# A change to a kernel

A Trainium2 kernel in Tile for eight cores. Each change is traced through the code before it is run; then its result is given, and at the end why.

## The inputs

From the reference program:

~~~python
kernel_name = 'mk_adaln_d1_jaxref_r8_ba7110'
~~~

The reference program's inputs, by name, type and shape, before any split over the cores:

~~~text
L0_attn_x: bfloat16 [1, 2048, 128]
L0_attn_w_qkv: bfloat16 [128, 16, 192]
L0_attn_w_out: bfloat16 [16, 64, 128]
L0_ffn_Wr: bfloat16 [8, 128]
L0_ffn_br: bfloat16 [8]
L0_ffn_W1: bfloat16 [8, 512, 128]
L0_ffn_b1: bfloat16 [8, 512]
L0_ffn_W2: bfloat16 [8, 128, 512]
L0_ffn_b2: bfloat16 [8, 128]
L0_c: bfloat16 [1, 128]
L0_wmod: bfloat16 [128, 768]
~~~

## The kernel

This version passes the check below. Lines that stand in the diff are not repeated here, as marked.

~~~python
# ... lines 1 to 3 stand in the diff
F32 = mybir.dt.float32
# ... lines 5 to 16 stand in the diff
        "L0_ffn_W2": (SHARD8, None, None),
    }
def kernel(tc, ins, outs):
    nc = tc.nc
    x = ins["L0_attn_x"]
    wqkv = ins["L0_attn_w_qkv"]
    wout = ins["L0_attn_w_out"]
    Wr, br = ins["L0_ffn_Wr"], ins["L0_ffn_br"]
# ... lines 25 to 31 stand in the diff
        tc.sbuf_pool(name="probs", bufs=4) as pp,
# ... lines 33 to 57 stand in the diff
        nc.sync.dma_start(out=w1n[:], in_=W1[0].rearrange("(c p) d -> p c d", p=128))
        w2n = cp.tile([128, 512], BF, name="w2n")
        nc.sync.dma_start(out=w2n[:], in_=W2[0])
        wo = cp.tile([128, 8, 128], BF, name="wo")
        nc.sync.dma_start(out=wo[:], in_=wout.rearrange("(r h) d e -> (h d) r e", h=2))
        b1n = cp.tile([32, 128], BF, name="b1n")
        nc.sync.dma_start(out=b1n[:], in_=b1.rearrange("e (c p) -> (e c) p", p=128))
        wrn = cp.tile([8, 128], BF, name="wrn")
        nc.sync.dma_start(out=wrn[:], in_=Wr[:, :])
        brn = cp.tile([1, 8], BF, name="brn")
# ... lines 68 to 315 stand in the diff
~~~

## The check

Each version is built for the chip and then run in the instruction-level simulator with its race detector on. The run must end, and the outputs must be finite and agree with the reference within bounds. A version can fail by a data race, a semaphore race, a deadlock, NaN or inf, wrong values, a read of memory that it has not written, or a refusal by the build. The simulator fills memory that was never written with NaN and refuses most reads of bytes that still belong to an earlier tile. Tile gives a tile its slot at its first write; tiles of one tag take their slots in the order in which the code first writes them, while other ready work may be reordered; a deadlock over slots is found when the kernel is built.

## Change 1, to the kernel above

~~~diff
--- before.py
+++ after.py
@@ -1,3 +1,4 @@
+from collections import deque
 import concourse.bass as bass
 import concourse.tile as tile
 from concourse import mybir
@@ -5,12 +6,16 @@
 BF = mybir.dt.bfloat16
 ALU = mybir.AluOpType
 ACT = mybir.ActivationFunctionType
+AX = mybir.AxisListType
+ET = mybir.EngineType
 GROUPS = [list(range(8))]
 SHARD8 = ("core_a", "core_b", "hbm")
 T = 2048
 CH = 512
 NCH = T // CH
 EPS = 1e-5
+QCHUNKS = [(0, 512), (512, 512), (1024, 512), (1536, 512)]
+PIECES = [(0, 1024), (1024, 1024)]
 def input_shard_spec():
     return {
         "L0_ffn_W1": (SHARD8, None, None),
@@ -25,7 +30,7 @@
     W1, b1, W2, b2 = ins["L0_ffn_W1"], ins["L0_ffn_b1"], ins["L0_ffn_W2"], ins["L0_ffn_b2"]
     c_in, wmod = ins["L0_c"], ins["L0_wmod"]
     out = outs[0]
-    PIECES = [(0, 1024), (1024, 1024)]
+    NP = len(PIECES)
     with (
         tc.sbuf_pool(name="const", bufs=1) as cp,
         tc.sbuf_pool(name="work", bufs=2) as wp,
@@ -33,25 +38,22 @@
         tc.psum_pool(name="psS", bufs=2) as psS,
         tc.psum_pool(name="psO", bufs=1) as psO,
         tc.psum_pool(name="psM", bufs=2) as psM,
+        tc.manual_schedule(engines={ET.PE, ET.DVE, ET.Activation, ET.Pool, ET.SP}),
     ):
+        nc.scalar.preload_act_table_set("natural_log_exp_and_others")
         wall = cp.tile([128, 8, 1024], BF, name="wall")
         orecv = [cp.tile([128, 8, n // 8], BF, name=f"orecv{i}") for i, (_, n) in enumerate(PIECES)]
         yrecv = [cp.tile([n // 8, 8, 128], BF, name=f"yrecv{i}") for i, (_, n) in enumerate(PIECES)]
-        pid_sp = nc.sync.partition_id()
-        xs = []
-        for c in range(NCH):
-            t = cp.tile([128, 4, 128], BF, name=f"xs{c}")
-            xs.append(t)
+        xs = [cp.tile([128, 4, 128], BF, name=f"xs{c}") for c in range(NCH)]
         xv = x[0].rearrange("(c p t) e -> c p t e", c=NCH, p=128)
+        cT = cp.tile([128, 1], BF, name="cT")
+        wm = cp.tile([128, 768], BF, name="wm")
+        wqn = cp.tile([128, 2, 3, 64], BF, name="wqn")
         nc.sync.dma_start(out=xs[0][:], in_=xv[0])
-        cT = cp.tile([128, 1], BF, name="cT")
         nc.scalar.dma_start(out=cT[:], in_=c_in.rearrange("o p -> p o"))
-        wm = cp.tile([128, 768], BF, name="wm")
-        nc.scalar.dma_start(out=wm[:], in_=wmod[:, :])
-        wqn = cp.tile([128, 2, 3, 64], BF, name="wqn")
-        nc.sync.dma_start(out=wqn[:].rearrange("e h s d -> e h (s d)"), in_=wqkv[:, bass.ds(pid_sp * 2, 2), :])
-        wq = cp.tile([128, 3, 2, 64], BF, name="wq")
-        nc.vector.tensor_copy(wq[:].rearrange("e s h d -> e h s d"), wqn[:])
+        nc.sync.dma_start(out=wm[:], in_=wmod[:, :])
+        pid_act = nc.scalar.partition_id()
+        nc.scalar.dma_start(out=wqn[:].rearrange("e h s d -> e h (s d)"), in_=wqkv[:, bass.ds(pid_act * 2, 2), :])
         for c in range(1, NCH):
             nc.sync.dma_start(out=xs[c][:], in_=xv[c])
         w1n = cp.tile([128, 4, 128], BF, name="w1n")
@@ -68,248 +70,409 @@
         nc.sync.dma_start(out=brn[:], in_=br[:].unsqueeze(0))
         b2n = cp.tile([1, 8, 128], BF, name="b2n")
         nc.sync.dma_start(out=b2n[:], in_=b2[:, :].unsqueeze(0))
+        pid_sp = nc.sync.partition_id()
         xown = []
         for i, (t0, n) in enumerate(PIECES):
             t = cp.tile([n // 8, 128], BF, name=f"xown{i}")
             nc.sync.dma_start(out=t[:], in_=x[0, bass.ds(pid_sp * (n // 8) + t0, n // 8), :])
             xown.append(t)
+        epsc = cp.tile([128, 1], F32, name="epsc")
+        nc.vector.memset(epsc[:], EPS)
+        mhalf = cp.tile([128, 4], F32, name="mhalf")
+        nc.vector.memset(mhalf[:], -0.5)
         identf = cp.tile([128, 128], F32, name="identf")
         nc.gpsimd.memset(identf[:], 1.0)
         nc.gpsimd.affine_select(out=identf[:], in_=identf[:], compare_op=ALU.is_equal, fill=0.0,
                                 base=0, pattern=[[1, 128]], channel_multiplier=-1)
         ident = cp.tile([128, 128], BF, name="ident")
-        nc.vector.tensor_copy(ident[:], identf[:])
+        nc.gpsimd.tensor_copy(ident[:], identf[:])
+        v = cp.tile([128, 16, 2, 65], BF, name="v")
+        nc.gpsimd.memset(v[:, :, :, 64:65], 1.0)
         onesf = cp.tile([128, 128], F32, name="onesf")
-        nc.vector.memset(onesf[:], 1.0)
+        nc.gpsimd.memset(onesf[:], 1.0)
         onerow = cp.tile([128, 128], BF, name="onerow")
-        nc.vector.memset(onerow[:], 0.0)
-        nc.vector.memset(onerow[0:1, :], 1.0)
-        epsc = cp.tile([128, 1], F32, name="epsc")
-        nc.vector.memset(epsc[:], EPS)
+        nc.gpsimd.memset(onerow[:], 0.0)
+        nc.gpsimd.memset(onerow[0:1, :], 1.0)
         desc8 = cp.tile([128, 8], F32, name="desc8")
         for e in range(8):
-            nc.vector.memset(desc8[:, e:e + 1], float(8 - e))
-        sg = cp.tile([128, 1], F32, name="sg")
-        nc.scalar.activation(sg[:], cT[:], ACT.Exp, scale=-1.0)
-        nc.vector.tensor_scalar_add(sg[:], sg[:], 1.0)
-        nc.vector.reciprocal(sg[:], sg[:])
-        sil = cp.tile([128, 1], F32, name="sil")
-        nc.vector.tensor_mul(sil[:], sg[:], cT[:])
-        sil2 = cp.tile([128, 2], BF, name="sil2")
-        nc.vector.tensor_copy(sil2[:, 0:1], sil[:])
-        nc.vector.tensor_sub(sil2[:, 1:2], sil[:], sil2[:, 0:1])
-        psm = psM.tile([128, 6, 2], F32, name="psmod", tag="m")
-        for j in range(6):
-            nc.tensor.matmul(psm[:, j, :], lhsT=wm[:, j * 128:(j + 1) * 128], rhs=sil2[:], start=True, stop=True)
-        mod2 = cp.tile([128, 6, 2], F32, name="mod2")
-        nc.vector.tensor_copy(mod2[:], psm[:])
+            nc.gpsimd.memset(desc8[:, e:e + 1], float(8 - e))
+        b2g = cp.tile([128, 8, 128], BF, name="b2g")
+        nc.gpsimd.memset(b2g[:], 0.0)
+        wq = cp.tile([128, 3, 2, 64], BF, name="wq")
         mod = cp.tile([128, 6], F32, name="mod")
-        nc.vector.tensor_add(mod[:], mod2[:, :, 0], mod2[:, :, 1])
         sc1 = cp.tile([128, 2], F32, name="sc1")
-        nc.vector.tensor_scalar_add(sc1[:], mod[:, 1::3], 1.0)
         gate = cp.tile([128, 2], F32, name="gate")
-        gmag = cp.tile([128, 2], F32, name="gmag")
-        gsgn = cp.tile([128, 2], F32, name="gsgn")
-        nc.vector.scalar_tensor_tensor(out=gmag[:], in0=mod[:, 2::3], scalar=-1.0, in1=mod[:, 2::3], op0=ALU.mult, op1=ALU.max)
-        nc.vector.tensor_scalar_max(gmag[:], gmag[:], 0.25)
-        nc.vector.tensor_scalar(gsgn[:], mod[:, 2::3], 0.0, 2.0, op0=ALU.is_ge, op1=ALU.mult)
-        nc.vector.scalar_tensor_tensor(out=gate[:], in0=gsgn[:], scalar=-1.0, in1=gmag[:], op0=ALU.add, op1=ALU.mult)
+        def modulation():
+            sg = cp.tile([128, 1], F32, name="sg")
+            nc.scalar.activation(sg[:], cT[:], ACT.Exp, scale=-1.0)
+            nc.vector.tensor_scalar_add(sg[:], sg[:], 1.0)
+            nc.vector.reciprocal(sg[:], sg[:])
+            sil = cp.tile([128, 1], F32, name="sil")
+            nc.vector.tensor_mul(sil[:], sg[:], cT[:])
+            sil2 = cp.tile([128, 2], BF, name="sil2")
+            nc.vector.tensor_copy(sil2[:, 0:1], sil[:])
+            nc.vector.tensor_sub(sil2[:, 1:2], sil[:], sil2[:, 0:1])
+            psm = psM.tile([128, 6, 2], F32, name="psmod", tag="m")
+            for j in range(6):
+                nc.tensor.matmul(psm[:, j, :], lhsT=wm[:, j * 128:(j + 1) * 128], rhs=sil2[:], start=True, stop=True)
+            yield
+            mod2 = cp.tile([128, 6, 2], F32, name="mod2")
+            nc.vector.tensor_copy(mod2[:], psm[:])
+            nc.vector.tensor_add(mod[:], mod2[:, :, 0], mod2[:, :, 1])
+            nc.vector.tensor_scalar_add(sc1[:], mod[:, 1::3], 1.0)
+            yield
+            gmag = cp.tile([128, 2], F32, name="gmag")
+            gsgn = cp.tile([128, 2], F32, name="gsgn")
+            nc.vector.scalar_tensor_tensor(out=gmag[:], in0=mod[:, 2::3], scalar=-1.0, in1=mod[:, 2::3],
+                                           op0=ALU.mult, op1=ALU.max)
+            nc.vector.tensor_scalar_max(gmag[:], gmag[:], 0.25)
+            nc.vector.tensor_scalar(gsgn[:], mod[:, 2::3], 0.0, 2.0, op0=ALU.is_ge, op1=ALU.mult)
+            nc.vector.scalar_tensor_tensor(out=gate[:], in0=gsgn[:], scalar=-1.0, in1=gmag[:],
+                                           op0=ALU.add, op1=ALU.mult)
         qT = cp.tile([128, T], BF, name="qT")
         kT = cp.tile([128, T], BF, name="kT")
-        v = cp.tile([128, 16, 2, 65], BF, name="v")
-        nc.vector.memset(v[:, :, :, 64:65], 1.0)
-        def ln_chunk(c):
+        ln = {}
+        def ln_stats(c, on_act):
             st = wp.tile([128, 4, 6], F32, name="st", tag="st")
             mv = wp.tile([128, 4, 2], F32, name="mv", tag="mv")
+            rs = wp.tile([128, 4], F32, name="rs", tag="rs")
             for t in range(4):
                 nc.vector.bn_stats(st[:, t, :], xs[c][:, t, :])
             for t in range(4):
                 nc.vector.bn_aggr(mv[:, t, :], st[:, t, :])
-            rs = wp.tile([128, 4], F32, name="rs", tag="rs")
-            nc.scalar.activation(rs[:], mv[:, :, 1], ACT.Ln, bias=epsc[:])
-            nc.scalar.activation(rs[:], rs[:], ACT.Exp, scale=-0.5)
+            if on_act:
+                nc.scalar.activation(rs[:], mv[:, :, 1], ACT.Ln, bias=epsc[:])
+                nc.scalar.activation(rs[:], rs[:], ACT.Exp, scale=-0.5)
+            else:
+                vr = wp.tile([128, 4], F32, name="vr", tag="vr")
+                nc.vector.tensor_scalar_add(vr[:], mv[:, :, 1], EPS)
+                nc.gpsimd.tensor_tensor(out=rs[:], in0=vr[:], in1=mhalf[:], op=ALU.pow)
+            ln[c] = (mv, rs)
+        def evac(eng, o, i):
+            if eng == "a":
+                nc.scalar.copy(o, i)
+            else:
+                nc.vector.tensor_copy(o, i)
+        def qkv(c, early, engs="vvvv"):
+            mv, rs = ln[c]
             xn = wp.tile([128, 4, 128], BF, name="xn", tag="xn")
+            if early:
+                nm = wp.tile([128, 4], F32, name="nm", tag="nm")
+                nc.vector.scalar_tensor_tensor(out=nm[:], in0=mv[:, :, 0], scalar=-1.0, in1=rs[:], op0=ALU.mult, op1=ALU.mult)
             for t in range(4):
-                nc.vector.tensor_scalar(xn[:, t, :], xs[c][:, t, :], mv[:, t, 0:1], rs[:, t:t + 1],
-                                        op0=ALU.subtract, op1=ALU.mult)
+                if early and t >= 2:
+                    nc.scalar.activation(xn[:, t, :], xs[c][:, t, :], ACT.Identity, bias=nm[:, t:t + 1], scale=rs[:, t:t + 1])
+                else:
+                    nc.vector.tensor_scalar(xn[:, t, :], xs[c][:, t, :], mv[:, t, 0:1], rs[:, t:t + 1],
+                                            op0=ALU.subtract, op1=ALU.mult)
+            yield
             pst = psM.tile([128, 4, 128], BF, name="pst", tag="m")
             for t in range(4):
                 nc.tensor.transpose(pst[:, t, :], xn[:, t, :], ident[:])
+            yield
             hT = wp.tile([128, 512], BF, name="hT", tag="hT")
-            nc.vector.tensor_scalar(hT[:].rearrange("e (p t) -> e t p", t=4), pst[:], sc1[:, 0:1], mod[:, 0:1],
-                                    op0=ALU.mult, op1=ALU.add)
+            ho = hT[:].rearrange("e (p t) -> e t p", t=4)
+            if engs[0] == "a":
+                nc.scalar.activation(ho, pst[:], ACT.Identity, bias=mod[:, 0:1], scale=sc1[:, 0:1])
+            else:
+                nc.vector.tensor_scalar(ho, pst[:], sc1[:, 0:1], mod[:, 0:1], op0=ALU.mult, op1=ALU.add)
+            yield
             cs = slice(c * CH, (c + 1) * CH)
-            for off, dst in ((0, qT), (1, kT)):
+            for w, dst in ((1, kT), (0, qT)):
                 ps = psM.tile([128, 512], F32, name="psqk", tag="m")
-                nc.tensor.matmul(ps[:], lhsT=wq[:, off, :, :].rearrange("e h d -> e (h d)"), rhs=hT[:], start=True, stop=True)
-                nc.vector.tensor_copy(dst[:, cs], ps[:])
+                nc.tensor.matmul(ps[:], lhsT=wq[:, w, :, :].rearrange("e h d -> e (h d)"), rhs=hT[:], start=True, stop=True)
+                evac(engs[1 + w], dst[:, cs], ps[:])
+                yield
             psv = psM.tile([128, 4, 2, 64], F32, name="psv", tag="m")
             for t in range(4):
-                nc.tensor.matmul(psv[:, t, :, :].rearrange("p h d -> p (h d)"), lhsT=hT[:, t * 128:(t + 1) * 128], rhs=wq[:, 2, :, :].rearrange("e h d -> e (h d)"),
-                                 start=True, stop=True)
-            nc.vector.tensor_copy(v[:, c * 4:(c + 1) * 4, :, 0:64], psv[:])
-        rinv = cp.tile([128, 16, 2], F32, name="rinv")
-        oT = cp.tile([128, T], BF, name="oT")
-        def attn_chunk(c):
-            acc = [psO.tile([128, 4, 65], F32, name=f"acc{h}", tag=f"acc{h}") for h in range(2)]
-            units = [[(j, 0, 0, 512)] for j in range(4 * c)]
-            units += [[(4 * c, 0, 0, 512)], [(4 * c + 1, 0, 1, 384)],
-                      [(4 * c + 2, 0, 2, 256), (4 * c + 3, 256, 3, 128)]]
-            first = [True, True]
-            for u in units:
-                s = psS.tile([128, 2, 512], F32, name="s", tag="S")
-                p = pp.tile([128, 2, 512], BF, name="p", tag="p")
-                wtot = sum(w for *_, w in u)
-                for (j, so, t0, w) in u:
-                    for h in range(2):
-                        hs = slice(h * 64, h * 64 + 64)
-                        q0 = c * CH + t0 * 128
-                        nc.tensor.matmul(s[:, h, so:so + w], lhsT=kT[hs, j * 128:(j + 1) * 128],
-                                         rhs=qT[hs, q0:q0 + w], start=True, stop=True)
-                nc.scalar.activation(p[:, :, 0:wtot], s[:, :, 0:wtot], ACT.Exp, scale=0.125)
-                for (j, so, t0, w) in u:
-                    if j >= 4 * c:
-                        nc.gpsimd.affine_select(out=p[:, :, so:so + 128], in_=p[:, :, so:so + 128],
-                                                compare_op=ALU.is_ge, fill=0.0, base=0,
-                                                pattern=[[0, 2], [1, 128]], channel_multiplier=-1)
-                for (j, so, t0, w) in u:
-                    for t in range(t0, 4):
-                        for h in range(2):
-                            o = so + (t - t0) * 128
-                            nc.tensor.matmul(acc[h][:, t, :], lhsT=p[:, h, o:o + 128], rhs=v[:, j, h, :],
-                                             start=first[h], stop=(j == 4 * c + 3), skip_group_check=True)
-                            first[h] = False
-            on = wp.tile([128, 4, 2, 64], BF, name="on", tag="on")
-            for h in range(2):
-                ri = rinv[:, c * 4:(c + 1) * 4, h]
-                nc.vector.reciprocal(ri, acc[h][:, :, 64])
-                nc.vector.tensor_tensor(out=on[:, :, h, :], in0=acc[h][:, :, 0:64],
-                                        in1=ri.unsqueeze(2).to_broadcast([128, 4, 64]), op=ALU.mult)
-            pst = psM.tile([128, 4, 128], BF, name="psto", tag="m")
-            for t in range(4):
-                nc.tensor.transpose(pst[:, t, :], on[:, t, :, :].rearrange("p h d -> p (h d)"), ident[:])
-            nc.vector.tensor_copy(oT[:, c * CH:(c + 1) * CH], pst[:].rearrange("p t q -> p (t q)"))
-        with tc.collective(replica_groups=GROUPS,
-                           shared_outs=[wall[:]] + [t[:] for t in orecv] + [t[:] for t in yrecv],
-                           sems=1 + 2 * len(PIECES)) as cc:
-            ln_chunk(0)
-            wown = cp.tile([128, 1024], BF, name="wown")
-            w2g = cp.tile([128, 512], BF, name="w2g")
+                nc.tensor.matmul(psv[:, t, :, :].rearrange("p h d -> p (h d)"), lhsT=hT[:, t * 128:(t + 1) * 128],
+                                 rhs=wq[:, 2, :, :].rearrange("e h d -> e (h d)"), start=True, stop=True)
+            yield
+            evac(engs[3], v[:, c * 4:(c + 1) * 4, :, 0:64], psv[:])
+        def ln_qkv(c):
+            ln_stats(c, False)
+            yield
+            yield
+            yield from qkv(c, False)
+        wown = cp.tile([128, 1024], BF, name="wown")
+        w2g = cp.tile([128, 512], BF, name="w2g")
+        b1T = cp.tile([128, 32], F32, name="b1T")
+        wrT = cp.tile([128, 8], F32, name="wrT")
+        wog = cp.tile([128, 8, 128], BF, name="wog")
+        brB = cp.tile([128, 8], F32, name="brB")
+        gB = [cp.tile([128, 128], F32, name=f"gB{g}") for g in range(2)]
+        def weights(cc):
             nc.gpsimd.tensor_scalar_mul(w2g[:], w2n[:], gate[:, 1:2])
             psw = psM.tile([128, 4, 128], BF, name="psw1", tag="m")
             for k in range(4):
                 nc.tensor.transpose(psw[:, k, :], w1n[:, k, :], ident[:])
+            yield
             nc.vector.tensor_copy(wown[:, 0:512], psw[:].rearrange("p a b -> p (a b)"))
+            yield
             psw = psM.tile([128, 4, 128], BF, name="psw2", tag="m")
             for k in range(4):
                 nc.tensor.transpose(psw[:, k, :], w2g[:, k * 128:(k + 1) * 128], ident[:])
+            yield
             nc.vector.tensor_copy(wown[:, 512:1024], psw[:].rearrange("p a b -> p (a b)"))
+            yield
             inc = cc.remote_dma_broadcast_einops(wall[:], wown[:], remote_sem=cc.sems[0], repeat="R p f -> S p R f")
             cc.wait_inc(cc.sems[0], inc, acquire=[wall[:]])
+            yield
+        def tables():
+            dgs = []
+            for g in range(2):
+                dg = wp.tile([128, 128], F32, name="dg", tag="dg")
+                nc.vector.tensor_scalar_mul(dg[:], identf[:], gate[:, g:g + 1])
+                dgs.append(dg)
+            yield
+            for g in range(2):
+                psg = psM.tile([128, 128], F32, name="psg", tag="m")
+                nc.tensor.matmul(psg[:], lhsT=onesf[:], rhs=dgs[g][:], start=True, stop=True)
+                yield
+                nc.vector.tensor_copy(gB[g][:], psg[:])
+                yield
+            nc.gpsimd.tensor_tensor(out=wog[:], in0=wo[:], in1=gB[0][:].unsqueeze(1).to_broadcast([128, 8, 128]),
+                                    op=ALU.mult)
             psb = psM.tile([128, 64], BF, name="psb", tag="m")
             nc.tensor.transpose(psb[:, 0:32], b1n[:], ident[0:32, 0:32])
-            b1T = cp.tile([128, 32], F32, name="b1T")
+            yield
             nc.vector.tensor_copy(b1T[:], psb[:, 0:32])
             psb = psM.tile([128, 64], BF, name="psb2", tag="m")
             nc.tensor.transpose(psb[:, 0:8], wrn[:], ident[0:8, 0:8])
-            wrT = cp.tile([128, 8], F32, name="wrT")
+            yield
             nc.vector.tensor_copy(wrT[:], psb[:, 0:8])
-            gB = []
-            for g in range(2):
-                dg = wp.tile([128, 128], F32, name="dg", tag="dg")
-                nc.vector.tensor_scalar_mul(dg[:], identf[:], gate[:, g:g + 1])
-                psg = psM.tile([128, 128], F32, name="psg", tag="m")
-                nc.tensor.matmul(psg[:], lhsT=onesf[:], rhs=dg[:], start=True, stop=True)
-                t = cp.tile([128, 128], F32, name=f"gB{g}")
-                nc.vector.tensor_copy(t[:], psg[:])
-                gB.append(t)
-            wog = cp.tile([128, 8, 128], BF, name="wog")
-            nc.gpsimd.tensor_tensor(out=wog[:], in0=wo[:], in1=gB[0][:].unsqueeze(1).to_broadcast([128, 8, 128]),
-                                    op=ALU.mult)
-            b2g = cp.tile([128, 8, 128], BF, name="b2g")
-            nc.gpsimd.memset(b2g[:], 0.0)
+            brf = cp.tile([1, 8], F32, name="brf")
+            nc.vector.tensor_copy(brf[:], brn[:])
             nc.vector.tensor_tensor(out=b2g[0:1, :, :], in0=b2n[:],
                                     in1=gB[1][0:1, :].unsqueeze(1).to_broadcast([1, 8, 128]), op=ALU.mult)
-            brf = cp.tile([1, 8], F32, name="brf")
-            nc.vector.tensor_copy(brf[:], brn[:])
+            yield
             psr = psM.tile([128, 8], F32, name="psbr", tag="m")
             nc.tensor.matmul(psr[:], lhsT=onesf[0:1, :], rhs=brf[:], start=True, stop=True)
-            brB = cp.tile([128, 8], F32, name="brB")
+            yield
             nc.vector.tensor_copy(brB[:], psr[:])
-            def piece(i, tail):
-                t0, n = PIECES[i]
-                m = n // 8
-                inc = cc.remote_dma_broadcast_einops(
-                    orecv[i][:], oT[:, t0:t0 + n].rearrange("p (s f) -> p s f", s=8),
-                    remote_sem=cc.sems[1 + 2 * i], rearrange="R p S f -> S p R f")
-                cc.wait_inc(cc.sems[1 + 2 * i], inc, acquire=[orecv[i][:]])
-                psx = psM.tile([128, 128], F32, name="psx", tag="m")
-                for r in range(8):
-                    nc.tensor.matmul(psx[0:m, :], lhsT=orecv[i][:, r, :], rhs=wog[:, r, :], start=(r == 0), stop=(r == 7))
-                x2 = wp.tile([128, 128], F32, name="x2", tag="x2")
-                nc.vector.tensor_add(x2[0:m, :], psx[0:m, :], xown[i][:])
-                st = wp.tile([128, 6], F32, name="st2", tag="st2")
-                mv = wp.tile([128, 2], F32, name="mv2", tag="mv2")
-                rs = wp.tile([128, 1], F32, name="rs2", tag="rs2")
-                nc.vector.bn_stats(st[0:m, :], x2[0:m, :])
-                nc.vector.bn_aggr(mv[0:m, :], st[0:m, :])
+        rinv = cp.tile([128, 16, 2], F32, name="rinv")
+        oT = cp.tile([128, T], BF, name="oT")
+        def chunk_units(q0, n):
+            kd = q0 // 128
+            segs = [(kd + i, i, n - 128 * i) for i in range(n // 128)] + [(j, 0, n) for j in range(kd)]
+            units = []
+            while segs:
+                u, used = [], 0
+                for sg in list(segs):
+                    if used + sg[2] <= 512:
+                        u.append((sg[0], used, sg[1], sg[2]))
+                        used += sg[2]
+                        segs.remove(sg)
+                units.append((u, used))
+            return units
+        steps = []
+        for ci, (q0, n) in enumerate(QCHUNKS):
+            us = chunk_units(q0, n)
+            for ui, (u, used) in enumerate(us):
+                steps.append((ci, u, used, ui == 0, ui == len(us) - 1))
+        S, P, ACC = {}, {}, {}
+        def qk(i):
+            ci, u, used, _, _ = steps[i]
+            s = psS.tile([128, 2, 512], F32, name="s", tag="S")
+            for (j, so, t0, w) in u:
+                for h in range(2):
+                    hs = slice(h * 64, h * 64 + 64)
+                    q0 = QCHUNKS[ci][0] + t0 * 128
+                    nc.tensor.matmul(s[:, h, so:so + w], lhsT=kT[hs, j * 128:(j + 1) * 128],
+                                     rhs=qT[hs, q0:q0 + w], start=True, stop=True)
+            S[i] = s
+        def ex(i):
+            ci, u, used, _, _ = steps[i]
+            p = pp.tile([128, 2, 512], BF, name="p", tag="p")
+            nc.scalar.activation(p[:, :, 0:used], S[i][:, :, 0:used], ACT.Exp, scale=0.125)
+            for (j, so, t0, w) in u:
+                if j >= QCHUNKS[ci][0] // 128:
+                    nc.gpsimd.affine_select(out=p[:, :, so:so + 128], in_=p[:, :, so:so + 128],
+                                            compare_op=ALU.is_ge, fill=0.0, base=0,
+                                            pattern=[[0, 2], [1, 128]], channel_multiplier=-1)
+            P[i] = p
+        def pv(i):
+            ci, u, used, fst, lst = steps[i]
+            nt = QCHUNKS[ci][1] // 128
+            if fst:
+                ACC[ci] = [psO.tile([128, 4, 65], F32, name=f"acc{h}", tag=f"acc{h}") for h in range(2)]
+            acc = ACC[ci]
+            mms = [(j, so + (t - t0) * 128, t, h) for (j, so, t0, w) in u for t in range(t0, nt) for h in range(2)]
+            for k, (j, o, t, h) in enumerate(mms):
+                nc.tensor.matmul(acc[h][:, t, :], lhsT=P[i][:, h, o:o + 128], rhs=v[:, j, h, :],
+                                 start=fst and k < 2, stop=lst and k >= len(mms) - 2, skip_group_check=True)
+        def normalise(ci):
+            q0, n = QCHUNKS[ci]
+            nt, k0 = n // 128, q0 // 128
+            on = wp.tile([128, 4, 2, 64], BF, name="on", tag="on")
+            for h in range(2):
+                ri = rinv[:, k0:k0 + nt, h]
+                nc.vector.reciprocal(ri, ACC[ci][h][:, 0:nt, 64])
+                nc.vector.tensor_tensor(out=on[:, 0:nt, h, :], in0=ACC[ci][h][:, 0:nt, 0:64],
+                                        in1=ri.unsqueeze(2).to_broadcast([128, nt, 64]), op=ALU.mult)
+            return on
+        def out_T(ci, on):
+            q0, n = QCHUNKS[ci]
+            nt = n // 128
+            pst = psM.tile([128, 4, 128], BF, name="psto", tag="m")
+            for t in range(nt):
+                nc.tensor.transpose(pst[:, t, :], on[:, t, :, :].rearrange("p h d -> p (h d)"), ident[:])
+            yield
+            nc.vector.tensor_copy(oT[:, q0:q0 + n], pst[:, 0:nt, :].rearrange("p t q -> p (t q)"))
+            yield
+        def piece(cc, i, tail):
+            t0, n = PIECES[i]
+            m = n // 8
+            inc = cc.remote_dma_broadcast_einops(
+                orecv[i][:], oT[:, t0:t0 + n].rearrange("p (s f) -> p s f", s=8),
+                remote_sem=cc.sems[1 + 2 * i], rearrange="R p S f -> S p R f")
+            cc.wait_inc(cc.sems[1 + 2 * i], inc, acquire=[orecv[i][:]])
+            yield
+            yield
+            psx = psM.tile([128, 128], F32, name="psx", tag="m")
+            for r in range(8):
+                nc.tensor.matmul(psx[0:m, :], lhsT=orecv[i][:, r, :], rhs=wog[:, r, :], start=(r == 0), stop=(r == 7))
+                if r == 3:
+                    yield
+            yield
+            x2 = wp.tile([128, 128], F32, name="x2", tag="x2")
+            nc.vector.tensor_add(x2[0:m, :], psx[0:m, :], xown[i][:])
+            st = wp.tile([128, 6], F32, name="st2", tag="st2")
+            mv = wp.tile([128, 2], F32, name="mv2", tag="mv2")
+            rs = wp.tile([128, 1], F32, name="rs2", tag="rs2")
+            nc.vector.bn_stats(st[0:m, :], x2[0:m, :])
+            nc.vector.bn_aggr(mv[0:m, :], st[0:m, :])
+            if tail:
                 nc.scalar.activation(rs[0:m, :], mv[0:m, 1:2], ACT.Ln, bias=epsc[0:m, :])
                 nc.scalar.activation(rs[0:m, :], rs[0:m, :], ACT.Exp, scale=-0.5)
-                xn = wp.tile([128, 128], F32, name="xn2", tag="xn2")
-                nc.vector.tensor_scalar(xn[0:m, :], x2[0:m, :], mv[0:m, 0:1], rs[0:m, 0:1], op0=ALU.subtract, op1=ALU.mult)
-                pst = psM.tile([128, 128], F32, name="pst2", tag="m")
-                nc.tensor.transpose(pst[:, 0:m], xn[0:m, :], identf[0:m, 0:m])
-                h2 = wp.tile([128, 128], BF, name="h2", tag="h2")
-                nc.vector.tensor_scalar(h2[:, 0:m], pst[:, 0:m], sc1[:, 1:2], mod[:, 3:4], op0=ALU.mult, op1=ALU.add)
-                h2f = wp.tile([128, 128], F32, name="h2f", tag="h2f")
-                nc.vector.tensor_scalar(h2f[:, 0:m], pst[:, 0:m], sc1[:, 1:2], mod[:, 3:4], op0=ALU.mult, op1=ALU.add)
-                psl = psM.tile([128, 8], F32, name="psl", tag="m")
-                nc.tensor.matmul(psl[0:m, :], lhsT=h2f[:, 0:m], rhs=wrT[:], start=True, stop=True)
-                lg = wp.tile([128, 8], F32, name="lg", tag="lg")
-                nc.vector.tensor_add(lg[0:m, :], psl[0:m, :], brB[0:m, :])
-                mx = wp.tile([128, 2], F32, name="mx", tag="mx")
-                nc.vector.reduce_max(mx[0:m, 0:1], lg[0:m, :], axis=mybir.AxisListType.X)
-                sc = wp.tile([128, 8], F32, name="sc", tag="sc")
-                nc.vector.scalar_tensor_tensor(out=sc[0:m, :], in0=lg[0:m, :], scalar=mx[0:m, 0:1], in1=desc8[0:m, :],
-                                               op0=ALU.is_ge, op1=ALU.mult)
-                nc.vector.reduce_max(mx[0:m, 1:2], sc[0:m, :], axis=mybir.AxisListType.X)
-                oh = wp.tile([128, 8], F32, name="oh", tag="oh")
-                nc.vector.tensor_scalar(oh[0:m, :], sc[0:m, :], mx[0:m, 1:2], None, op0=ALU.is_equal)
-                prev = x2
-                for e in range(8):
-                    psz = psM.tile([128, 4, 128], F32, name="psz", tag="m")
-                    for k in range(4):
-                        nc.tensor.matmul(psz[:, k, 0:m], lhsT=wall[:, e, k * 128:(k + 1) * 128], rhs=h2[:, 0:m],
-                                         start=True, stop=True)
-                    hz = wp.tile([128, 4, 128], BF, name="hz", tag="hz")
-                    for k in range(4):
-                        bb = b1T[:, e * 4 + k:e * 4 + k + 1]
-                        if tail and k % 2:
-                            nc.scalar.activation(hz[:, k, 0:m], psz[:, k, 0:m], ACT.Relu, bias=bb)
-                        else:
-                            nc.vector.tensor_scalar(hz[:, k, 0:m], psz[:, k, 0:m], bb, 0.0, op0=ALU.add, op1=ALU.max)
-                    psy = psM.tile([128, 128], F32, name="psy", tag="m")
-                    for k in range(4):
-                        nc.tensor.matmul(psy[0:m, :], lhsT=hz[:, k, 0:m], rhs=wall[:, e, 512 + k * 128:512 + (k + 1) * 128],
-                                         start=(k == 0), stop=False)
-                    nc.tensor.matmul(psy[0:m, :], lhsT=onerow[:, 0:m], rhs=b2g[:, e, :], start=False, stop=True)
-                    if e < 7:
-                        ya = wp.tile([128, 128], F32, name="ya", tag="ya")
+            else:
+                vr = wp.tile([128, 1], F32, name="vr2", tag="vr2")
+                nc.vector.tensor_scalar_add(vr[0:m, :], mv[0:m, 1:2], EPS)
+                nc.gpsimd.tensor_tensor(out=rs[0:m, :], in0=vr[0:m, :], in1=mhalf[0:m, 0:1], op=ALU.pow)
+            yield
+            xn = wp.tile([128, 128], F32, name="xn2", tag="xn2")
+            nc.vector.tensor_scalar(xn[0:m, :], x2[0:m, :], mv[0:m, 0:1], rs[0:m, 0:1], op0=ALU.subtract, op1=ALU.mult)
+            yield
+            pst = psM.tile([128, 128], F32, name="pst2", tag="m")
+            nc.tensor.transpose(pst[:, 0:m], xn[0:m, :], identf[0:m, 0:m])
+            yield
+            h2 = wp.tile([128, 128], BF, name="h2", tag="h2")
+            nc.vector.tensor_scalar(h2[:, 0:m], pst[:, 0:m], sc1[:, 1:2], mod[:, 3:4], op0=ALU.mult, op1=ALU.add)
+            h2f = wp.tile([128, 128], F32, name="h2f", tag="h2f")
+            nc.vector.tensor_scalar(h2f[:, 0:m], pst[:, 0:m], sc1[:, 1:2], mod[:, 3:4], op0=ALU.mult, op1=ALU.add)
+            yield
+            def zmm(e):
+                if tail:
+                    zt = psS.tile([128, 2, 512], F32, name="ztail", tag="S")[:, 0, :].rearrange("p (k t) -> p k t", k=4)
+                else:
+                    zt = psM.tile([128, 4, 128], F32, name="psz", tag="m")
+                for k in range(4):
+                    nc.tensor.matmul(zt[:, k, 0:m], lhsT=wall[:, e, k * 128:(k + 1) * 128], rhs=h2[:, 0:m],
+                                     start=True, stop=True)
+                return zt
+            def relu(e, zt):
+                hz = wp.tile([128, 4, 128], BF, name="hz", tag="hz")
+                for k in range(4):
+                    bb = b1T[:, e * 4 + k:e * 4 + k + 1]
+                    if tail and k >= 2:
+                        nc.scalar.activation(hz[:, k, 0:m], zt[:, k, 0:m], ACT.Relu, bias=bb)
                     else:
-                        ya = wp.tile([128, 128], BF, name="yo", tag="yo")
-                    nc.vector.scalar_tensor_tensor(out=ya[0:m, :], in0=psy[0:m, :], scalar=oh[0:m, e:e + 1], in1=prev[0:m, :],
-                                                   op0=ALU.mult, op1=ALU.add)
-                    prev = ya
-                inc = cc.remote_dma_broadcast_einops(yrecv[i][:], prev[0:m, :], remote_sem=cc.sems[2 + 2 * i],
-                                                     repeat="R p e -> S p R e")
-                cc.wait_inc(cc.sems[2 + 2 * i], inc, acquire=[yrecv[i][:]])
-                nc.sync.dma_start(out=out[0, t0:t0 + n, :].rearrange("(r p) e -> p r e", r=8), in_=yrecv[i][:])
-            attn_chunk(0)
-            ln_chunk(1)
-            attn_chunk(1)
-            ln_chunk(2)
-            ln_chunk(3)
-            attn_chunk(2)
-            piece(0, False)
-            attn_chunk(3)
-            piece(1, True)
+                        nc.vector.tensor_scalar(hz[:, k, 0:m], zt[:, k, 0:m], bb, 0.0, op0=ALU.add, op1=ALU.max)
+                return hz
+            psl = psM.tile([128, 8], F32, name="psl", tag="m")
+            nc.tensor.matmul(psl[0:m, :], lhsT=h2f[:, 0:m], rhs=wrT[:], start=True, stop=True)
+            zt = zmm(0)
+            yield
+            lg = wp.tile([128, 8], F32, name="lg", tag="lg")
+            nc.vector.tensor_add(lg[0:m, :], psl[0:m, :], brB[0:m, :])
+            hz = relu(0, zt)
+            zt = zmm(1)
+            yield
+            mx = wp.tile([128, 2], F32, name="mx", tag="mx")
+            nc.vector.reduce_max(mx[0:m, 0:1], lg[0:m, :], axis=AX.X)
+            sc = wp.tile([128, 8], F32, name="sc", tag="sc")
+            nc.vector.scalar_tensor_tensor(out=sc[0:m, :], in0=lg[0:m, :], scalar=mx[0:m, 0:1], in1=desc8[0:m, :],
+                                           op0=ALU.is_ge, op1=ALU.mult)
+            nc.vector.reduce_max(mx[0:m, 1:2], sc[0:m, :], axis=AX.X)
+            oh = wp.tile([128, 8], F32, name="oh", tag="oh")
+            nc.vector.tensor_scalar(oh[0:m, :], sc[0:m, :], mx[0:m, 1:2], None, op0=ALU.is_equal)
+            prev = x2
+            for e in range(8):
+                if e < 7:
+                    hzn = relu(e + 1, zt)
+                    yield
+                psy = psM.tile([128, 128], F32, name="psy", tag="m")
+                for k in range(4):
+                    nc.tensor.matmul(psy[0:m, :], lhsT=hz[:, k, 0:m], rhs=wall[:, e, 512 + k * 128:512 + (k + 1) * 128],
+                                     start=(k == 0), stop=False)
+                nc.tensor.matmul(psy[0:m, :], lhsT=onerow[:, 0:m], rhs=b2g[:, e, :], start=False, stop=True)
+                if e < 6:
+                    zt = zmm(e + 2)
+                ya = wp.tile([128, 128], F32 if e < 7 else BF, name="ya", tag="ya" if e < 7 else "yo")
+                yield
+                nc.vector.scalar_tensor_tensor(out=ya[0:m, :], in0=psy[0:m, :], scalar=oh[0:m, e:e + 1], in1=prev[0:m, :],
+                                               op0=ALU.mult, op1=ALU.add)
+                prev = ya
+                hz = hzn
+            inc = cc.remote_dma_broadcast_einops(yrecv[i][:], prev[0:m, :], remote_sem=cc.sems[2 + 2 * i],
+                                                 repeat="R p e -> S p R e")
+            cc.wait_inc(cc.sems[2 + 2 * i], inc, acquire=[yrecv[i][:]])
+            nc.sync.dma_start(out=out[0, t0:t0 + n, :].rearrange("(r p) e -> p r e", r=8), in_=yrecv[i][:])
+        def run(g):
+            for _ in g:
+                pass
+        with tc.collective(replica_groups=GROUPS,
+                           shared_outs=[wall[:]] + [t[:] for t in orecv] + [t[:] for t in yrecv],
+                           sems=1 + 2 * NP) as cc:
+            mg = modulation()
+            ln_stats(0, True)
+            next(mg)
+            g0 = qkv(0, True, "vava")
+            next(g0)
+            nc.vector.tensor_copy(wq[:].rearrange("e s h d -> e h s d"), wqn[:])
+            next(g0)
+            next(mg)
+            run(g0)
+            ln_stats(1, True)
+            g1 = qkv(1, True, "avav")
+            side = [g1, mg]
+            queue = deque([ln_qkv(2), tables(), weights(cc), ln_qkv(3)])
+            WIDTH = 2
+            def advance():
+                while len(side) < WIDTH and queue:
+                    side.append(queue.popleft())
+                for g in list(side):
+                    try:
+                        next(g)
+                    except StopIteration:
+                        side.remove(g)
+            N = len(steps)
+            done_tokens = 0
+            pi = 0
+            qk(0)
+            for i in range(N):
+                ex(i)
+                if i + 1 < N:
+                    if steps[i + 1][3]:
+                        need = QCHUNKS[steps[i + 1][0]][0] // CH
+                        gen = {1: g1}.get(need)
+                        while gen is not None and gen in side:
+                            advance()
+                    qk(i + 1)
+                if i >= 1:
+                    pv(i - 1)
+                    if steps[i - 1][4]:
+                        ci = steps[i - 1][0]
+                        on = normalise(ci)
+                        queue.appendleft(out_T(ci, on))
+                        done_tokens += QCHUNKS[ci][1]
+                        if pi < NP and sum(PIECES[pi]) == done_tokens:
+                            queue.insert(1, piece(cc, pi, False))
+                            pi += 1
+                advance()
+            pv(N - 1)
+            on = normalise(steps[N - 1][0])
+            queue.append(out_T(steps[N - 1][0], on))
+            while side or queue:
+                advance()
+            run(piece(cc, NP - 1, True))
~~~

### Trace

1. Hunks in order.
- Header: `deque`, `AX`, `ET`; `QCHUNKS` is four chunks of 512, `PIECES` two of 1024.
- Pools: `tc.manual_schedule` over PE, DVE, Activation, Pool and SP; table preload; loads reordered, `wqn` now on the scalar queue.
- Constants: more memsets on GpSimd; new `mhalf`; `b2g` zeroed early.
- `modulation`, `ln_stats`, `qkv`, `ln_qkv`, `weights`, `tables`, `out_T`, `piece` become generators, mostly holding PSUM tag `m` (2 slots) across `yield`.
- Attention: `chunk_units`, `qk`, `ex`, `pv`, `normalise` over tags `S`, `acc0`, `acc1`, `p`.
- Driver: `side` (width 2), `queue`, `advance`, and a main loop with a guard `gen = {1: g1}.get(need)`.

2. PSUM space. `s` is 2×512 fp32 = 4 KiB, two banks, times 2 slots = 4 banks. `acc0` and `acc1` take one bank each (4×65×4 = 1040 bytes). `m` takes 2 banks. The total is 8, which fits exactly.

3. Operands. `nc.gpsimd.tensor_tensor(out=rs[:], in0=vr[:], in1=mhalf[:], op=ALU.pow)` uses SBUF only, so the rule that GpSimd has no PSUM access holds. `w2g` and `wog` on GpSimd also read SBUF. `mhalf` is filled by `nc.vector.memset(mhalf[:], -0.5)` before any use. Whether the builder takes `pow` there, the Trainium skill does not say. The scalar evacuation in `engs[0] == "a"` reads bf16 from PSUM, and the skill's PSUM page lets ScalarE read any aligned dtype.

4. PSUM accumulation in `pv`. Each chunk's first unit is the full diagonal segment, so its pairs start `(t0,h0)`, `(t0,h1)`. `start=fst and k < 2` sets the start flag once per accumulator bank. The Trainium skill's PSUM page says a starting matmul clears the written bits of the whole bank and that later matmuls overwrite where the bit is clear. Slices t = 1..3 therefore overwrite first and add later. This closes.

5. Number of steps. Chunk 0: segments 512, 384, 256, 128 pack as {512}, {384+128}, {256}: 3 units. Chunk 1 adds four off-diagonal 512 units: 7. Chunk 2: 3+8 = 11. Chunk 3: 3+12 = 15. Step numbers are 0–2, 3–9, 10–20, 21–35, so N = 36. First steps of chunks are 3, 10 and 21, whose `qk` is issued in iterations i = 2, 9 and 20.

6. Before the loop. `next(mg)` issues `psm`; `g0` issues `xn`, then `pst`; the second `next(mg)` writes `mod` and `sc1`; `run(g0)` completes chunk 0. Does `hT` read `sc1` too early? No, the `next(mg)` before `run(g0)` closes it. `wq` is copied before the first projection.

7. Does the guard cover every chunk? `need = QCHUNKS[steps[i + 1][0]][0] // CH` gives 1, 2, 3, while `{1: g1}` answers only for 1. Chunks 2 and 3 rely on how far `ln_qkv(2)` and `ln_qkv(3)` have progressed. A hand run decides. One `ln_qkv` takes nine calls: 1 statistics, 2 nothing, 3 `xn`, 4 `pst`, 5 `hT`, 6 writes `kT`, 7 writes `qT`, 8 `psv`, 9 writes `v` and ends.

8. First trips. i=0: g1 call 1, and `mg` ends. i=1: g1 call 2, L2 (`ln_qkv(2)`) call 1. At i=2 the guard loops `advance()` five times: g1 calls 3–7, L2 calls 2–6. Then `qk(3)`; the closing `advance` gives L2 call 7 and tables call 1. i=3: L2 call 8, tables call 2; `normalise(0)` has put `out_T(0)` at the front. i=4: L2 call 9 ends, tables call 3. Chunk 2 is complete well before `qk(10)` at i=9, so that suspicion closes.

9. Middle trips. Tables needs ten calls and ends at i=11. `out_T(0)` runs i=5,6,7. `weights` (six calls) runs i=8 to 13. At i=10 `pv(9)` ends chunk 1; `done_tokens` is 1024, so `queue.appendleft(out_T(ci, on))` and `queue.insert(1, piece(cc, pi, False))` make the queue `[out_T(1), piece 0, ln_qkv(3)]`. `ln_qkv(3)` has been pushed behind the piece. `out_T(1)` runs i=12,13,14. At i=14 the piece takes the slot freed by `weights`.

10. Last critical trips. `ln_qkv(3)` enters `side` at i=15: call 1 at i=15, call 2 at 16, call 3 at 17, call 4 at 18, call 5 (`hT`) at 19. Call 6, the first write of `kT[:, 1536:2048]`, falls in the `advance()` that ends i=20. But in i=20 `qk(i + 1)`, that is `qk(21)`, stands before that `advance()`. `{1: g1}.get(3)` is `None`, so `while gen is not None and gen in side` does nothing.

11. What `qk(21)` reads. Its unit is segment (12, 0, 512): `lhsT=kT[hs, 1536:1664]` and `rhs=qT[hs, 1536:2048]`. The only writer of these columns is `evac(engs[1 + w], dst[:, cs], ps[:])` with c=3, in calls 6 and 7, later in the code. `kT` and `qT` have one slot each and no initial memset, so these bytes have never been written. Could scheduling move the writes ahead? The hazard is recorded in code order as a read followed by a write, so the write is held behind the matmul; manual scheduling keeps PE in that order too. The tiles already hold slots from chunk 0, so the missing columns need not stop the build.

12. Further consequence. `pv(21)` at i=22 reads `v[:, 12, h, :]` before call 9 at i=23. Columns 0:64 there are also unwritten; only the ones column was set.

13. Could an `m` slot deadlock refuse the build first? At i=22 the piece's call 9 holds `psl` and `zt` of expert 0, then `ln_qkv(3)` call 8 asks for a third tile, `psv`. Its PE write waits for `psl`'s reader, `nc.vector.tensor_add(lg[0:m, :], psl[0:m, :], brB[0:m, :])`, at i=23. That instruction needs only the earlier `psl` matmul and `brB`, not any PE work behind `psv`; nothing on DVE before it needs `psv`. No cycle. At i=25 `psto`, `psy` and the next `zt` meet likewise: the `oT` copy depends only on earlier transposes. This closes by per-engine order.

14. Other slots. `hz` holds at most two tiles, since `relu(e + 2)` follows `psy(e)`. `S`: `ex(i-1)` reads its tile before `qk(i+1)` reuses the slot. The accumulators are read by `normalise` before the next chunk's `pv`. No race appears.

15. Weighing. The read in steps 10 and 11 is certain on every schedule, because the issue order is fixed in Python, and precedes the `v` read of step 12. Unwritten bytes are NaN-filled, so the scores would also become NaN; the first fault is the read itself. The forecast is a failure on a read of never-written `kT` and `qT` columns for chunk 3, with NaN as the symptom that could be reported instead.

Verdict before the run: it reads memory that it has not written, or goes out of bounds (chance of passing: 4 in 100).

### Result

The version read memory that it had not written, or went out of bounds.

~~~text
concourse.bass_interp.WorkerFailure: Worker process crashed during simulation: 1 (exit code 1), 2 (exit code 1), 3 (exit code 1), 4 (exit code 1), 5 (exit code 1), 6 (exit code 1), 7 (exit code 1), 8 (exit code 1)
Worker 1 raised RuntimeError: Attempt to read data for sbuf tensor kT_188 (id: 41) accessed memory that's uninitialized
(The other workers' errors are in this exception's `raised`, and on stderr.)
~~~

## Trying a fix

Steps 10 and 11 found it: `kT_188` in Worker 1's message is `kT`, whose columns 1536:1664 `qk(21)` reads. The guard must finish `ln_qkv(3)` wherever it waits, in `queue` or `side`; that covers `v` too. Chunk 2 gets the same guard.

~~~diff
--- before.py
+++ after.py
@@ -437,5 +437,6 @@
             g1 = qkv(1, True, "avav")
             side = [g1, mg]
-            queue = deque([ln_qkv(2), tables(), weights(cc), ln_qkv(3)])
+            g2, g3 = ln_qkv(2), ln_qkv(3)
+            queue = deque([g2, tables(), weights(cc), g3])
             WIDTH = 2
             def advance():
@@ -456,6 +457,6 @@
                     if steps[i + 1][3]:
                         need = QCHUNKS[steps[i + 1][0]][0] // CH
-                        gen = {1: g1}.get(need)
-                        while gen is not None and gen in side:
+                        gen = {1: g1, 2: g2, 3: g3}.get(need)
+                        while gen is not None and (gen in side or gen in queue):
                             advance()
                     qk(i + 1)
~~~

At i=20 the guard makes four `advance()` calls, so `kT`, `qT` and `v` of chunk 3 precede `qk(21)`. Piece 0 makes calls 7 to 10 in the same interleaving as before. The new order is `psy`, `zt`, then `psto` over two `m` slots; `psto` waits only for DVE work fed by earlier matmuls, so no cycle is expected. A fault hidden in the tail or in the numbers remains the main risk. Chance of passing: 85 in 100.

The patched version passed the check.

The pass bears out the missing guard. For chunk 2 the new entry makes no calls, since `g2` ended at i=4. The patch cures the fault; it gives up spreading the last four calls of `g3` over the main loop, and holds `qk(21)` behind the `v` work, which `pv(21)` is the first to need. `piece` still follows `out_T(1)` and `weights` by queue position alone, without a guard. The patched version was not run on a chip.

## Why change 1 failed

The deciding rule is one of order: dependencies follow the order in which the code issues the accesses, so a read traced first is never made to wait for a later write. In the kernel before change 1, `ln_chunk(3)` stood ahead of `attn_chunk(3)`. A chip's output would be harmed: by the code's order TensorE would multiply leftover SBUF bytes, giving wrong rows for chunk 3 (not run).

The trace in hindsight. Steps 7 to 11 decided it, and they hold. The recount agrees: 36 steps, chunk starts at 3, 10 and 21, nine calls per `ln_qkv`, ten for `tables`, six for `weights`, first call of `ln_qkv(3)` at i=15. One item of step 1 is false: `ln_stats` has no `yield`, so it is a plain function that runs whole when it is called, as in `ln_stats(0, True)` and in the first call of `ln_qkv`. The counts do not depend on it.

Step 3 left `pow` on GpSimd open, and step 13 argued slot order for two places only. The crash came "during simulation", so the build accepted both, and the patched version passed with `pow` in place; the chip's view of `pow` is not settled. In the patched version `psto` is issued at i=21 instead of i=24, and the build accepted that order too.

The second fault of step 12, in `v`, is absent from the patched version, because its loop runs `g3` to the end.

To carry over. When straight calls become generators advanced a step at a time, count for each consumer whether its producer's writing call has already run, with every generator inserted ahead of it included; a guard that covers only one chunk leaves the later ones to queue timing.
